# A change to a kernel

A Trainium2 kernel in raw Bass. Each change is traced through the code before it is run; then its result is given, and at the end why.

## The inputs

From the reference program:

~~~python
kernel_name = 'mk_early_fusion_d1_tok_img1024_r4_bdf444'
~~~

The reference program's inputs, by name, type and shape:

~~~text
x: float32 [64, 3, 84, 84]
txt: float32 [64, 77, 256]
L0_tok_pixel_masks: float32 [4, 1, 168, 168]
L0_tok_conv_w: float32 [256, 3, 14, 14]
L0_tok_class_emb: float32 [256]
L0_tok_la_ln_q_g: float32 [256]
L0_tok_la_ln_q_b: float32 [256]
L0_tok_la_wq: float32 [256, 256]
L0_tok_la_ln_kv_g: float32 [256]
L0_tok_la_ln_kv_b: float32 [256]
L0_tok_la_wkv: float32 [256, 512]
L0_tok_la_proj_w: float32 [256, 256]
L0_tok_la_proj_b: float32 [256]
L0_tok_ga_ln_q_g: float32 [256]
L0_tok_ga_ln_q_b: float32 [256]
L0_tok_ga_wq: float32 [256, 256]
L0_tok_ga_ln_kv_g: float32 [256]
L0_tok_ga_ln_kv_b: float32 [256]
L0_tok_ga_wkv: float32 [256, 512]
L0_tok_ga_proj_w: float32 [256, 256]
L0_tok_ga_proj_b: float32 [256]
L0_tok_mod_w: float32 [256, 256]
L0_tok_mod_b: float32 [256]
L0_attn_w_qkv: float32 [768, 256]
L0_attn_b_qkv: float32 [768]
L0_attn_w_out: float32 [256, 256]
L0_attn_b_out: float32 [256]
L0_ffn_w_gate: int32 [768, 256]
L0_ffn_w_up: int32 [768, 256]
L0_ffn_w_down: int32 [256, 768]
~~~

## The kernel

This version passes the check below. Parts that the changes do not touch are left out, as marked.

~~~python
import math
from contextlib import ExitStack
import concourse.bass as bass
from concourse import mybir
F32 = mybir.dt.float32
F32R = mybir.dt.float32r
I32 = mybir.dt.int32
ALU = mybir.AluOpType
ACT = mybir.ActivationFunctionType
AX = mybir.AxisListType
P = 128
C = 256
CK = C // P
B = 64
H8, DH = 8, 32
WIN = 9
NW = 4
RT = B * NW // P
NT = RT * WIN
KP, KN = 118, 5
PATCH = 3 * 14 * 14
KL = PATCH - KP * (KN - 1)
TOK_SCALE = C ** -0.5
LN_EPS = 1e-5
TXT = 77
S = NW + 1 + TXT
T = B * S
NH, HD = 16, 16
HID = 768
HK = HID // P
G = 8
NG = B // G
TG = G * S
HALF = TG // 2
SH = G // 2
ROWS = [0, 128, 256, 384, 512, TG - P]
NR = len(ROWS)
PAIR = 2 * S
SC = NH * S
VD = HD + 1
VS = 32
VW = (NH - 1) * VD + VS
COS_EPS = 1e-7
POWER = -3.2
HALF_PI = 1.5707963267948966
# ... lines 46 to 48 left out
SCALE_Q = 1.0 / 127.0
LN_EXP = "natural_log_exp_and_others"
SIG_ATAN = "sigmoid_and_others"
class Names:
    def __init__(self, nc, stack):
        self.nc, self.stack = nc, stack
    def sb(self, name, *shape, dt=F32):
        return self.stack.enter_context(self.nc.sbuf_tensor(name, [P, *shape], dt))
    def sem(self, name):
        return self.stack.enter_context(self.nc.semaphore(name))
class Weights:
    def __init__(self, mem):
# ... lines 61 to 70 left out
        self.gu_lo = mem.sb("w_gate_up_lo", CK, 2 * HID, dt=F32R)
        self.d = mem.sb("w_down", HK, C)
def tokenizer(nc, a, w, ps, h_all):
    with ExitStack() as stack:
# ... lines 75 to 79 left out
        gu_float = gu_int.bitcast(F32)
        d_int = ints[:, CK * 2 * HID:CK * 2 * HID + HK * C].rearrange("p (k n) -> p k n", k=HK)
        used = [CK * 2 * HID + HK * C]
        def late(*shape):
            n = math.prod(shape)
            view = patches[:].rearrange("p k n -> p (k n)")[:, used[0]:used[0] + n]
            used[0] += n
            assert used[0] <= KN * NT * P
            names = "abc"[:len(shape)]
            spec = f"p ({' '.join(names)}) -> p {' '.join(names)}"
            return view.rearrange(spec, **dict(zip(names[:-1], shape[:-1])))
# ... lines 91 to 162 left out
        def cols(bank, c, n):
            return ps[:, bank, c:c + n]
        @block.sync
        def _(sync):
            def patch_load(j):
                c0, c1 = j * WIN * P, (j + 1) * WIN * P
                sync.dma_start(patches[0:KP, 0:KN - 1, c0:c1],
                               a["patches"][0:KP * (KN - 1), c0:c1].rearrange("(k p) n -> p k n", p=KP)
                               ).then_inc(patches_loaded[j], 16)
                sync.dma_start(patches[0:KL, KN - 1, c0:c1], a["patches"][KP * (KN - 1):PATCH, c0:c1]
                               ).then_inc(patches_loaded[j], 16)
# ... lines 174 to 242 left out
            def rsqrt(dst, var, got, n, done):
                act.wait_ge(got, n)
                act.activation(dst, var, ACT.Ln, bias=LN_EPS).then_inc(act_step, 1)
                act_count[0] += 1
                act.wait_ge(act_step, act_count[0])
                act.activation(dst, dst, ACT.Exp, scale=-0.5).then_inc(done, 1)
            def evac_pe(t):
                act.wait_ge(conv_done, t + 1)
                act.activation(pe[:, t, :], cols(t % 4, 0, C), ACT.Copy).then_inc(pe_ready, 1)
            def evac_kv(t):
                act.wait_ge(kv_done, t + 1)
                act.activation(kv[:, t, :], cols(6 + t % 2, 0, 2 * C), ACT.Copy).then_inc(kv_ready, 1)
# ... lines 255 to 287 left out
        def _(dve):
            count = [0]
            def link(ins):
                count[0] += 1
                ins.then_inc(dve_step, 1)
                dve.wait_ge(dve_step, count[0])
            def step(ins):
                count[0] += 1
                ins.then_inc(dve_step, 1)
            def stats(st_, mv_, x, done):
                link(dve.bn_stats(st_, x))
                dve.bn_aggr(mv_, st_).then_inc(done, 1)
            def patch_stats(j):
                for t in range(j * WIN, (j + 1) * WIN):
                    dve.wait_ge(pe_ready, t + 1)
                    step(dve.bn_stats(st[:, t, :], pe[:, t, :]))
                dve.wait_ge(dve_step, count[0])
                for t in range(j * WIN, (j + 1) * WIN):
                    last = dve.bn_aggr(mv[:, t, :], st[:, t, :])
                    step(last) if t < (j + 1) * WIN - 1 else last.then_inc(mv_ready, 1)
            def patch_hats(j):
                dve.wait_ge(rstd_ready, j + 1)
                dve.wait_ge(mv_ready, j + 1)
                for t in range(j * WIN, (j + 1) * WIN):
                    dve.tensor_scalar(hat[:, t, :], pe[:, t, :], mv[:, t, 0:1], rstd[:, t:t + 1],
                                      ALU.subtract, ALU.mult).then_inc(hat_done, 1)
            def window_mean(j):
                link(dve.tensor_reduce(red[:, j, :], pe[:, j * WIN:(j + 1) * WIN, :].rearrange("p n c -> p c n"),
                                       AX.X, ALU.add))
                link(dve.tensor_scalar(red[:, j, :], red[:, j, :], 1.0 / WIN, None, ALU.mult))
                stats(rst[:, j, :], rmv[:, j, :], red[:, j, :], red_mv_ready)
            def gained(dst, bank, c0, gb):
                for c in range(CK):
                    ins = dve.tensor_scalar(dst[:, c, :], cols(bank, c0 + c * P, P), gains[:, gb, c:c + 1],
                                            gains[:, gb + 1, c:c + 1], ALU.mult, ALU.add)
                    if c < CK - 1:
                        step(ins)
                return ins
            def kvT_tile(t):
                dve.wait_ge(tr_done, t + 1)
                if t >= 4:
                    dve.wait_ge(kv_done, t - 3)
                gained(kvT[:, t % 4], 4 + t % 2, 0, 2).then_inc(kvT_ready, 1)
# ... lines 331 to 420 left out
        def _(pe_):
            def conv(t):
                pe_.wait_ge(patches_loaded[t // WIN], 32)
                if t >= 4:
                    pe_.wait_ge(pe_ready, t - 3)
                for k in range(KN):
                    kk = KP if k < KN - 1 else KL
                    last = pe_.matmul(cols(t % 4, 0, C), patches[0:kk, k, t * P:(t + 1) * P], conv_w[0:kk, k, :],
                                      start=(k == 0), stop=(k == KN - 1))
                last.then_inc(conv_done, 1)
            def transposes(bank, c0, src, done):
                for c in range(CK):
                    last = pe_.transpose(cols(bank, c0 + c * P, P), src[:, c * P:(c + 1) * P], w.ident[:])
                last.then_inc(done, 1)
            def tr(t):
                pe_.wait_ge(hat_done, t + 1)
                if t >= 2:
                    pe_.wait_ge(kvT_ready, t - 1)
                transposes(4 + t % 2, 0, hat[:, t, :], tr_done)
            def product(out, lhsT, rhs, done, bias=None, m=P):
                extra = [] if bias is None else bias
                for c in range(CK):
                    last = pe_.matmul(out, lhsT[:, c, :], rhs[:, c, :], start=(c == 0),
                                      stop=(c == CK - 1 and not extra))
                for n, r in enumerate(extra):
                    last = pe_.matmul(out, ones[0:1, 0:m], rows[0:1, r, :], start=False, stop=(n == len(extra) - 1))
                last.then_inc(done, 1)
            def kv_tile(t):
                pe_.wait_ge(kvT_ready, t + 1)
                if t >= 2:
                    pe_.wait_ge(kv_ready, t - 1)
                product(cols(6 + t % 2, 0, 2 * C), kvT[:, t % 4], wkv, kv_done)
# ... lines 453 to 513 left out
def transformer(nc, a, w, ps, h_all, out):
    with ExitStack() as stack:
        mem = Names(nc, stack)
        sb, sem = mem.sb, mem.sem
        h_in = sb("h_in", NR, C)
        h_bias = sb("h_bias", NR, C)
        h2 = sb("h2", NR, C)
        x1, x2 = h_in, h_in
        x1T = sb("x1T", CK, TG)
        x2T, x2T_lo = sb("x2T", CK, TG, dt=F32R), sb("x2T_lo", CK, TG, dt=F32R)
        stats = sb("stats", NR, 6)
        mv1, mv2 = sb("mv1", NR, 2), sb("mv2", NR, 2)
        rstd1, rstd2 = sb("rstd1", NR), sb("rstd2", NR)
        qT, qT_lo = sb("qT", CK, 2, TG, dt=F32R), sb("qT_lo", CK, 2, TG, dt=F32R)
        kT, kT_lo = sb("kT", CK, TG, dt=F32R), sb("kT_lo", CK, TG, dt=F32R)
        raw = sb("qk_raw", 3, HALF)
        sq = sb("sq", 2, HALF)
        inv = sb("inv_norm", 2, HALF)
        vw_all = sb("v_weighted", G, VW)
        vw = vw_all[:, :, 0:NH * VD].rearrange("p s (h d) -> p s h d", d=VD)
# ... lines 534 to 538 left out
        o = sb("o", 2, C)
        oT = sb("oT", CK, TG)
        hid = sb("hidden", HK, TG)
        sig = sb("sigmoid", 2, HALF)
        act_gate = sig
        h_loaded, hr_loaded = sem("h_loaded"), sem("hr_loaded")
        hb_ready = sem("hb_ready")
        mv1_ready, mv2_ready = sem("mv1_ready"), sem("mv2_ready")
        rstd1_ready, rstd2_ready = sem("rstd1_ready"), sem("rstd2_ready")
        x1_ready, x2_ready = sem("x1_ready"), sem("x2_ready")
        x1_tr, x2_tr = sem("x1_tr"), sem("x2_tr")
        x1T_ready, x2T_ready = sem("x1T_ready"), sem("x2T_ready")
        x2_high = sem("x2_high")
        v_done, v_ready = sem("v_done"), sem("v_ready")
        qk_done, sq_ready, raw_ready = sem("qk_done"), sem("sq_ready"), sem("raw_ready")
        n2_done, n2_ln, inv_ready = sem("n2_done"), sem("n2_ln"), sem("inv_ready")
        unit_ready, hi_ready = sem("unit_ready"), sem("hi_ready")
        q_lo_ready, k_lo_ready = sem("q_lo_ready"), sem("k_lo_ready")
        s_done, clip_ready = sem("s_done"), sem("clip_ready")
        ln_ready, x_ready = sem("ln_ready"), sem("x_ready")
        tanh_ready, atan_ready = sem("tanh_ready"), sem("atan_ready")
        ln_g, a_ready = sem("ln_g"), sem("a_ready")
        mass_ready, rm_ready, vw_ready = sem("mass_ready"), sem("rm_ready"), sem("vw_ready")
        pv_done, outT_ready, out_tr = sem("pv_done"), sem("outT_ready"), sem("out_tr")
        osum_ready, orec_ready, o_ready = sem("osum_ready"), sem("orec_ready"), sem("o_ready")
        pad_ready = sem("pad_ready")
        o_tr = sem("o_tr")
        oT_ready = sem("oT_ready")
        op_done, h2_ready = sem("op_done"), sem("h2_ready")
        gu_done, sig_ready = sem("gu_done"), sem("sig_ready")
        gate_ready, hid_ready = sem("gate_ready"), sem("hid_ready")
        down_done, y_ready = sem("down_done"), sem("y_ready")
        stored = sem("stored")
        rstd_ln = sem("rstd_ln")
        block = stack.enter_context(nc.Block())
        HV = G // 2
        UNITS = 2 * HK
        STEPS_AT = [[], [("logs", 0)], [("logs", 1)],
                    [("logs", 2), ("set", SIG_ATAN), ("tanh", 0)],
                    [("atan", 0), ("set", LN_EXP), ("logs", 3)],
                    [("ln", 0), ("logs", 4)], [("exp", 0), ("logs", 5)], [("logs", 6)]]
        ANGLES_AT = {-1: (1, "tanh"), 1: (2, "tanh"), 3: (3, "tanh"), 5: (1, "atan"), 7: (2, "atan"), 9: (3, "atan")}
        POWERS = [(1, "ln"), (1, "exp"), (2, "ln"), (3, "ln"), (2, "exp"), (3, "exp")]
        MASS_AT = {0: 1, 1: 2, 3: 3}
        X2_AT = 5
        OUT_ON_DVE = {0, 1}
        V_AT = {4: 0, 5: 1, 6: 2, 7: 3}
        DOWN_AT = {-1: (0,), 0: (1,), 1: (2,), 2: (3,), 3: (4,), 4: (5,)}
        JOBS = []
        for s in range(-1, G + 1):
            if 0 <= s < G:
                JOBS.append(("pv", s, 0, outT_ready, G, s))
                JOBS.append(("out", s, 0, o_ready, G, s))
            if s > 0:
                JOBS.append(("oT", s - 1, 0, oT_ready, G, s - 1))
            JOBS += [("down", t, -1, y_ready, NR, t) for t in DOWN_AT.get(s, ())]
            if s in V_AT:
                JOBS.append(("v", V_AT[s], 1, v_ready, 4, V_AT[s]))
        JOBS += [("x1T", n, 2, x1T_ready, 3, n) for n in range(3)]
        JOBS += [("qk", (kind, u), 2, raw_ready if kind == "proj" else n2_ln, 8, u) for kind, u in QK_ORDER]
        JOBS += [("x2T", n, 0, x2T_ready, 3, n) for n in range(3)]
        JOBS += [("gu", (kind, u), 0, gate_ready if kind == "gate" else hid_ready, UNITS, u)
                 for u in range(UNITS) for kind in ("gate", "up")]
        assert len(JOBS) % 4 == 0
        NUMBER = {(j[0], j[1]): n for n, j in enumerate(JOBS)}
        def claim(eng, it, before, now, stage, which):
            n = NUMBER[stage, which]
            bank, back, offs = 4 + n % 4, 0, now
            n -= 4
            while True:
                if n < 0:
                    if back:
                        return bank
                    n, back, offs = n + len(JOBS), 1, before
                _, _, off, read, per, i = JOBS[n]
                if off in offs:
                    eng.wait_ge(read, (it + off - back) * per + i + 1)
                    return bank
                n -= 4
        def bank(b, n, rows=P, c=0):
            return ps[0:rows, b, c:c + n]
        def iterate(eng, body):
            every = {-1, 0, 1, 2}
            body(-2, set(), {2})
            body(-1, {2}, {1, 2})
            body(0, {1, 2}, {0, 1, 2})
            with eng.Fori(1, NG - 2) as it:
                body(it, every, every)
            body(NG - 2, every, {-1, 0, 1})
            body(NG - 1, {-1, 0, 1}, {-1, 0})
            body(NG, {-1, 0}, {-1})
        def unit_place(u, q, k, e=0):
            f, hf = UNIT_OF[u]
            cols = slice(hf * HALF, (hf + 1) * HALF)
            return q[:, f, e, cols] if f < CK else k[:, f - CK, cols]
        @block.sync
        def _(sync):
            rows_in = h_all.rearrange("b s c -> (b s) c")
            rows_out = out.rearrange("b s c -> (b s) c")
            def part(rows, g):
                return rows[g * TG:(g + 1) * TG] if isinstance(g, int) else rows[bass.ds(g * TG, TG)]
            def load(dst, g, done):
                rows = part(rows_in, g)
                sync.dma_start(dst[:, 0:NR - 1, :],
                               rows[0:P * (NR - 1)].rearrange("(t p) c -> p t c", p=P)).then_inc(done, 16)
                sync.dma_start(dst[:, NR - 1, :], rows[TG - P:TG]).then_inc(done, 16)
            def body(it, before, now):
                if 2 in now:
                    if 2 in before:
                        sync.wait_ge(x1_tr, (it + 2) * 3)
                    if 0 in before:
                        sync.wait_ge(x2_tr, (it - 1) * 3 + 3)
                    load(h_in, it + 2, h_loaded)
                if -1 in now:
                    sync.wait_ge(y_ready, it * NR)
                    dst = part(rows_out, it - 1)
                    sync.dma_start(dst[0:P * (NR - 1)].rearrange("(t p) c -> p t c", p=P), h2[:, 0:NR - 1, :]
                                   ).then_inc(stored, 16)
                    rest = TG - P * (NR - 1)
                    sync.dma_start(dst[P * (NR - 1):TG], h2[P - rest:P, NR - 1, :]).then_inc(stored, 16)
                if 1 in now:
                    if 0 in now:
                        sync.wait_ge(h2_ready, (it + 1) * NR)
                    load(h_bias, it + 1, hr_loaded)
            iterate(sync, body)
            sync.wait_ge(stored, 32 * NG)
        @block.gpsimd
        def _(pool):
            pool.memset(vw_all[:, :, NH * VD:VW], 0.0).then_inc(pad_ready, 1)
            def scale_values(it, k):
                pool.wait_ge(rm_ready, it * HV + k + 1)
                for s in (2 * k, 2 * k + 1):
                    last = pool.tensor_tensor(vw[0:S, s, :, 0:HD], vw[0:S, s, :, 0:HD],
                                              vw[0:S, s, :, HD:VD].to_broadcast([S, NH, HD]), ALU.mult)
                last.then_inc(vw_ready, 1)
            def difference(g, s):
                pool.wait_ge(ln_ready, g * G + s + 1)
                pool.tensor_tensor(sc[0:S, s, :], lnp[0:S, s % 2, :], sc[0:S, s, :], ALU.subtract).then_inc(x_ready, 1)
            def add_bias(it):
                pool.wait_ge(hr_loaded, 32 * (it + 1))
                pool.tensor_tensor(h_bias[:], h_bias[:], w.out_bias[:].unsqueeze(1).to_broadcast([P, NR, C]), ALU.add
                                   ).then_inc(hb_ready, 1)
            def body(it, before, now):
                for s in range(G):
                    if 0 in now and s in MASS_AT:
                        scale_values(it, MASS_AT[s])
                    if 0 in now and s == 4:
                        add_bias(it)
                    if 1 in now and s:
                        difference(it + 1, s - 1)
                if 1 in now:
                    difference(it + 1, G - 1)
                for u in range(4, 8 if 2 in now else 0):
                    pool.wait_ge(hi_ready, (it + 2) * 8 + u + 1)
                    pool.tensor_tensor(unit_place(u, qT_lo, kT_lo), raw[:, u % 3, :], unit_place(u, qT, kT),
                                       ALU.subtract).then_inc(k_lo_ready, 1)
                if 1 in now:
                    scale_values(it + 1, 0)
            iterate(pool, body)
        @block.scalar
        def _(act):
            def rstd_order(it, which):
                if isinstance(it, int) and it < 0:
                    return it + 3
                if isinstance(it, int) and it > NG - 3:
                    return NG + it + 1
                return 2 * it + 2 + which
            def rstd(dst, mv, got, g, done, order):
                act.wait_ge(got, g + 1)
                act.activation(dst[:], mv[:, :, 1], ACT.Ln, bias=LN_EPS).then_inc(rstd_ln, 1)
                act.wait_ge(rstd_ln, order)
                act.activation(dst[:], dst[:], ACT.Exp, scale=-0.5).then_inc(done, 1)
            def logs(it, s):
                act.wait_ge(clip_ready, it * 2 * G + 2 * s + 2)
                if s >= 2:
                    act.wait_ge(x_ready, it * G + s - 1)
                act.activation(lnp[0:S, s % 2, :], sc[0:S, s, :], ACT.Ln, bias=1.0)
                act.activation(sc[0:S, s, :], sc[0:S, s, :], ACT.Ln, bias=1.0, scale=-1.0).then_inc(ln_ready, 1)
            def qk_raw(g, u):
                f, hf = UNIT_OF[u]
                b = 4 + NUMBER["qk", ("proj", u)] % 4
                act.wait_ge(qk_done, g * 8 + u + 1)
                if u >= 2:
                    act.wait_ge(n2_done, g * 8 + u - 1)
                act.activation(sq[:, u % 2, :], bank(b, HALF), ACT.Square, bias=w.q_bias[:, f:f + 1]
                               ).then_inc(sq_ready, 1)
                if u >= 3:
                    act.wait_ge(q_lo_ready if u < 7 else k_lo_ready, g * 4 + (u - 3) % 4 + 1)
                act.activation(raw[:, u % 3, :], bank(b, HALF), ACT.Identity, bias=w.q_bias[:, f:f + 1]
                               ).then_inc(raw_ready, 1)
            def qk_norm(g, u):
                b = 4 + NUMBER["qk", ("norm", u)] % 4
                act.wait_ge(n2_done, g * 8 + u + 1)
                if u >= 2:
                    act.wait_ge(unit_ready, g * 8 + u - 1)
                act.activation(inv[:, u % 2, :], bank(b, HALF), ACT.Ln, bias=N2_BIAS, scale=N2_SCALE
                               ).then_inc(n2_ln, 1)
                act.wait_ge(n2_ln, g * 8 + u + 1)
                act.activation(inv[:, u % 2, :], inv[:, u % 2, :], ACT.Exp, bias=N2_SHIFT, scale=-0.5
                               ).then_inc(inv_ready, 1)
            def two(k):
                return sc[0:S, 2 * k:2 * k + 2, :]
            def angle(g, k, step):
                if step == "tanh":
                    act.wait_ge(x_ready, g * G + 2 * k + 2)
                    act.activation(two(k), two(k), ACT.Tanh, scale=0.25).then_inc(tanh_ready, 1)
                else:
                    act.wait_ge(tanh_ready, g * HV + k + 1)
                    act.activation(two(k), two(k), ACT.Arctan).then_inc(atan_ready, 1)
            def sigmoid(g, u):
                b = 4 + NUMBER["gu", ("gate", u)] % 4
                act.wait_ge(gu_done, g * UNITS + u + 1)
                if u >= 2:
                    act.wait_ge(gate_ready, g * UNITS + u - 1)
                act.activation(sig[:, u % 2, :], bank(b, HALF), ACT.Sigmoid).then_inc(sig_ready, 1)
            def power(g, k, step):
                if step == "ln":
                    act.wait_ge(atan_ready, g * HV + k + 1)
                    act.activation(two(k), two(k), ACT.Ln, bias=1.0 + HALF_PI, scale=-2.0).then_inc(ln_g, 1)
                else:
                    act.wait_ge(ln_g, g * HV + k + 1)
                    act.activation(two(k), two(k), ACT.Exp, scale=POWER).then_inc(a_ready, 1)
            def out_turned(it, s):
                act.wait_ge(o_tr, it * G + s + 1)
                act.activation(oT[:, :, s * S:(s + 1) * S],
                               bank(4 + NUMBER["oT", s] % 4, CK * S).rearrange("p (c n) -> p c n", c=CK), ACT.Copy
                               ).then_inc(oT_ready, 1)
            def weighted_out(it, s):
                act.wait_ge(pv_done, it * G + s + 1)
                act.activation(outT[:, s % 2, :], bank(4 + NUMBER["pv", s] % 4, NH * S // 4), ACT.Copy
                               ).then_inc(outT_ready, 1)
            def body(it, before, now):
                if now == {2}:
                    act.preload_act_table_set(LN_EXP)
                for s in range(G):
                    if 0 in now and s not in OUT_ON_DVE:
                        weighted_out(it, s)
                    if s == 2 and 2 in now:
                        rstd(rstd1, mv1, mv1_ready, it + 2, rstd1_ready, rstd_order(it, 1))
                    for step, n in STEPS_AT[s] if 1 in now else ():
                        if step == "logs":
                            logs(it + 1, n)
                        elif step == "set":
                            act.preload_act_table_set(n)
                        elif step in ("tanh", "atan"):
                            angle(it + 1, n, step)
                        else:
                            power(it + 1, n, step)
                    if 0 in now and s:
                        out_turned(it, s - 1)
                if 1 in now:
                    logs(it + 1, G - 1)
                if 0 in now:
                    out_turned(it, G - 1)
                    if 2 not in now:
                        rstd(rstd2, mv2, mv2_ready, it, rstd2_ready, rstd_order(it, 2))
                for u in range(8 if 2 in now else 0):
                    qk_raw(it + 2, u)
                    if u:
                        qk_norm(it + 2, u - 1)
                    if u == X2_AT - 1 and 0 in now:
                        rstd(rstd2, mv2, mv2_ready, it, rstd2_ready, rstd_order(it, 2))
                if 2 in now:
                    qk_norm(it + 2, 7)
                if now & {0, 1}:
                    act.preload_act_table_set(SIG_ATAN)
                for u in range(-1, UNITS):
                    if u >= 0 and 0 in now:
                        sigmoid(it, u)
                    if 1 in now and u in ANGLES_AT:
                        angle(it + 1, *ANGLES_AT[u])
                if 1 in now:
                    act.preload_act_table_set(LN_EXP)
                    for k, step in POWERS:
                        power(it + 1, k, step)
            iterate(act, body)
        @block.vector
        def _(dve):
            def moments(h, mv, done):
                for t in range(NR):
                    last = dve.bn_stats(stats[:, t, :], h[:, t, :])
                dve.drain()
                for t in range(NR):
                    last = dve.bn_aggr(mv[:, t, :], stats[:, t, :])
                last.then_inc(done, 1)
            def moments1(g):
                dve.wait_ge(h_loaded, 32 * (g + 1))
                moments(h_in, mv1, mv1_ready)
            def moments2(g):
                dve.wait_ge(h2_ready, NR * (g + 1))
                moments(h2, mv2, mv2_ready)
            def turned2(g):
                for n in range(3):
                    b = 4 + NUMBER["x2T", n] % 4
                    if n < CK:
                        places = [(slice(0, 4 * P), bank(b, 4 * P), n)]
                    else:
                        tail = bank(b, 4 * P).rearrange("p (c n) -> p c n", c=CK)
                        rest = TG - 5 * P
# ... lines 838 to 847 left out
            def normalise(x, h, mv, rs, mv_got, rs_got, g, done):
                dve.wait_ge(mv_got, g + 1)
                dve.wait_ge(rs_got, g + 1)
                for t in range(NR):
                    dve.tensor_scalar(x[:, t, :], h[:, t, :], mv[:, t, 0:1], rs[:, t:t + 1],
                                      ALU.subtract, ALU.mult).then_inc(done, 1)
            def turned(xT, stage, tr, ready, g):
                for n in range(3):
                    b = 4 + NUMBER[stage, n] % 4
                    dve.wait_ge(tr, g * 3 + n + 1)
                    if n < CK:
                        dve.tensor_copy(xT[:, n, 0:4 * P], bank(b, 4 * P)).then_inc(ready, 1)
                    else:
                        tail = bank(b, 4 * P).rearrange("p (c n) -> p c n", c=CK)
                        rest = TG - 5 * P
                        dve.tensor_copy(xT[:, :, 4 * P:5 * P], tail[:, :, 0:P])
                        dve.tensor_copy(xT[:, :, 5 * P:TG], tail[:, :, 2 * P - rest:2 * P]).then_inc(ready, 1)
            def values(it, k):
                b = 4 + NUMBER["v", k] % 4
                dve.wait_ge(v_done, it * 4 + k + 1)
                for i in range(2):
                    last = dve.tensor_tensor(vw[0:S, 2 * k + i, :, 0:HD],
                                             bank(b, C, S, i * C).rearrange("p (h d) -> p h d", d=HD),
                                             w.v_bias[0:S].rearrange("p (h d) -> p h d", d=HD), ALU.add)
                last.then_inc(v_ready, 1)
            def clip(g, s, q):
                dve.wait_ge(s_done, g * 2 * G + 2 * s + q + 1)
                dve.tensor_scalar(sc[0:S, s, 4 * PAIR * q:4 * PAIR * (q + 1)].rearrange("p (b n) -> p b n", b=2),
                                  ps[0:S, 2 * q:2 * q + 2, 0:2 * PAIR], -1.0 + COS_EPS, 1.0 - COS_EPS,
                                  ALU.max, ALU.min).then_inc(clip_ready, 1)
            def qk_unit(g, u):
                dve.wait_ge(inv_ready, g * 8 + u + 1)
                dve.wait_ge(raw_ready, g * 8 + u + 1)
                dve.scalar_tensor_tensor(out=raw[:, u % 3, :], in0=inv[:, u % 2, :], scalar=1e12,
                                         in1=raw[:, u % 3, :], op0=ALU.min, op1=ALU.mult).then_inc(unit_ready, 1)
            def qk_high(g, u):
                dve.wait_ge(unit_ready, g * 8 + u + 1)
                if u < 4:
                    for e in range(2):
                        last = dve.tensor_scalar(unit_place(u, qT, kT, e), raw[:, u % 3, :], w.head_row[:, e:e + 1],
                                                 None, ALU.mult)
                else:
                    last = dve.tensor_copy(unit_place(u, qT, kT), raw[:, u % 3, :])
                last.then_inc(hi_ready, 1)
            def q_low(g, u):
                dve.wait_ge(hi_ready, g * 8 + u + 1)
                for e in range(2):
                    last = dve.scalar_tensor_tensor(
                        out=unit_place(u, qT_lo, kT_lo, e), in0=raw[:, u % 3, :], scalar=w.head_row[:, e:e + 1],
                        in1=unit_place(u, qT, kT, e), op0=ALU.mult, op1=ALU.subtract)
                last.then_inc(q_lo_ready, 1)
            def mlp_unit(g, u):
                j, hf = u % HK, u // HK
                dve.wait_ge(sig_ready, g * UNITS + u + 1)
                dve.tensor_tensor(act_gate[:, u % 2, :], bank(4 + NUMBER["gu", ("gate", u)] % 4, HALF),
                                  sig[:, u % 2, :], ALU.mult).then_inc(gate_ready, 1)
                dve.wait_ge(gate_ready, g * UNITS + u + 1)
                dve.tensor_tensor(hid[:, j, hf * HALF:(hf + 1) * HALF],
                                  bank(4 + NUMBER["gu", ("up", u)] % 4, HALF), act_gate[:, u % 2, :], ALU.mult
                                  ).then_inc(hid_ready, 1)
            def result(g, t):
                dve.wait_ge(down_done, g * NR + t + 1)
                dve.tensor_tensor(h2[:, t, :], bank(4 + NUMBER["down", t] % 4, C), h2[:, t, :], ALU.add
                                  ).then_inc(y_ready, 1)
            def key_mass(it, k):
                dve.wait_ge(a_ready, it * HV + k + 1)
                dve.wait_ge(v_ready, it * 4 + k + 1)
                dve.tensor_reduce(mass[0:S, k % 2, :], sc[0:S, 2 * k:2 * k + 2, :].rearrange("p s (h q) -> p (s h) q", q=S),
                                  AX.X, ALU.add).then_inc(mass_ready, 1)
                dve.wait_ge(mass_ready, it * HV + k + 1)
                dve.reciprocal(vw[0:S, 2 * k:2 * k + 2, :, HD], mass[0:S, k % 2, :].rearrange("p (s h) -> p s h", h=NH)
                               ).then_inc(rm_ready, 1)
            def weighted_out(it, s):
                dve.wait_ge(pv_done, it * G + s + 1)
                dve.tensor_copy(outT[:, s % 2, :], bank(4 + NUMBER["pv", s] % 4, NH * S // 4)).then_inc(outT_ready, 1)
            def head_out(it, s):
                pv = bank(4 + NUMBER["out", s] % 4, NH * VS, S).rearrange("p (h d) -> p h d", d=VS)
                dve.wait_ge(out_tr, it * G + s + 1)
                dve.tensor_scalar(osum[0:S, s % 2, :], pv[:, :, HD], 1e-12, None, ALU.max).then_inc(osum_ready, 1)
                dve.wait_ge(osum_ready, it * G + s + 1)
                dve.reciprocal(osum[0:S, s % 2, :], osum[0:S, s % 2, :]).then_inc(orec_ready, 1)
                dve.wait_ge(orec_ready, it * G + s + 1)
                if s >= 2:
                    dve.wait_ge(o_tr, it * G + s - 1)
                dve.tensor_tensor(o[0:S, s % 2, :].rearrange("p (h d) -> p h d", d=HD), pv[:, :, 0:HD],
                                  osum[0:S, s % 2, :].unsqueeze(2).to_broadcast([S, NH, HD]), ALU.mult
                                  ).then_inc(o_ready, 1)
            def residual(it, t, before):
                dve.wait_ge(op_done, it * NR + t + 1)
                if t == 0:
                    dve.wait_ge(hb_ready, it + 1)
                    if 0 in before:
                        dve.wait_ge(stored, 32 * it)
                dve.tensor_tensor(h2[:, t, :], bank(t % 4, C), h_bias[:, t, :], ALU.add).then_inc(h2_ready, 1)
            def body(it, before, now):
                out_, score, proj = 0 in now, 1 in now, 2 in now
                down = -1 in now
                for t in DOWN_AT[-1] if down else ():
                    result(it - 1, t)
                if proj:
                    if not out_:
                        moments1(it + 2)
                for s in range(G):
                    if out_ and s in OUT_ON_DVE:
                        weighted_out(it, s)
                    if score:
                        clip(it + 1, s, 0)
                    if out_:
                        head_out(it, s)
                    if score:
                        clip(it + 1, s, 1)
                    if out_ and s in MASS_AT:
                        key_mass(it, MASS_AT[s])
                    for t in DOWN_AT.get(s, ()) if down else ():
                        result(it - 1, t)
                    if score and s in V_AT:
                        values(it + 1, V_AT[s])
                    if proj and out_ and s == 1:
                        moments1(it + 2)
                    if proj and s == 6:
                        normalise(x1, h_in, mv1, rstd1, mv1_ready, rstd1_ready, it + 2, x1_ready)
                if out_:
                    for t in range(NR):
                        residual(it, t, before)
                if proj:
                    turned(x1T, "x1T", x1_tr, x1T_ready, it + 2)
                if out_:
                    moments2(it)
                    if not proj:
                        normalise(x2, h2, mv2, rstd2, mv2_ready, rstd2_ready, it, x2_ready)
                if proj:
                    for u in range(8):
                        if out_ and u == X2_AT:
                            normalise(x2, h2, mv2, rstd2, mv2_ready, rstd2_ready, it, x2_ready)
                        qk_unit(it + 2, u)
                        qk_high(it + 2, u)
                        if u < 4:
                            q_low(it + 2, u)
                if out_:
                    turned2(it)
                if score:
                    key_mass(it + 1, 0)
                if out_:
                    for u in range(UNITS):
                        mlp_unit(it, u)
            iterate(dve, body)
        @block.tensor
        def _(pe):
            def values(it, k, before, now):
                b = claim(pe, it, before, now, "v", k)
                if k == 0:
                    pe.wait_ge(x1T_ready, 3 * (it + 2))
                for i in range(2):
                    c0 = (2 * k + i) * S
                    for c in range(CK):
                        last = pe.matmul(bank(b, C, S, i * C), x1T[:, c, c0:c0 + S], w.v[:, c, :],
                                         start=(c == 0), stop=(c == CK - 1))
                last.then_inc(v_done, 1)
            def scores(it, s, q, before):
                g = it + 1
                if s == 0 and q == 0:
                    pe.wait_ge(hi_ready, 8 * (g + 1))
                    pe.wait_ge(q_lo_ready, 4 * (g + 1))
                    pe.wait_ge(k_lo_ready, 4 * (g + 1))
                    if 0 in before:
                        pe.wait_ge(h2_ready, it * NR)
                if s:
                    pe.wait_ge(clip_ready, g * 2 * G + 2 * (s - 1) + q + 1)
                at = slice(s * S, (s + 1) * S)
                for r in (2 * q, 2 * q + 1):
                    rows = slice(32 * r, 32 * r + 32)
                    for c in range(CK):
                        for n, (k_, q_) in enumerate(((kT, qT), (kT, qT_lo), (kT_lo, qT))):
                            last = pe.matmul(bank(r, PAIR, S, c * PAIR), k_[rows, c, at], q_[rows, c, :, at],
                                             start=(n == 0), stop=(n == 2))
                last.then_inc(s_done, 1)
            def turn(it, x, ready, stage, tr, g, before, now):
                for n in range(3):
                    b = claim(pe, it, before, now, stage, n)
                    if n == 0:
                        pe.wait_ge(ready, g * NR + 4)
                    if n == 2:
                        pe.wait_ge(ready, g * NR + NR)
                    parts = [(t, n) for t in range(4)] if n < CK else [(t, c) for c in range(CK) for t in (4, 5)]
                    for i, (t, c) in enumerate(parts):
                        last = pe.transpose(bank(b, P, P, i * P), x[:, t, c * P:(c + 1) * P], w.ident[:])
                    last.then_inc(tr, 1)
            def qk(it, before, now):
                g = it + 2
                pe.wait_ge(x1T_ready, 3 * g + 2)
                for kind, u in QK_ORDER:
                    b = claim(pe, it, before, now, "qk", (kind, u))
                    f, hf = UNIT_OF[u]
                    if (kind, u) == ("proj", 1):
                        pe.wait_ge(x1T_ready, 3 * (g + 1))
                    if kind == "proj":
                        for c in range(CK):
                            last = pe.matmul(bank(b, HALF), w.qk[:, c, f * P:(f + 1) * P],
                                             x1T[:, c, hf * HALF:(hf + 1) * HALF], start=(c == 0), stop=(c == CK - 1))
                        last.then_inc(qk_done, 1)
                    else:
                        pe.wait_ge(sq_ready, g * 8 + u + 1)
                        pe.matmul(bank(b, HALF), w.head_sum[:], sq[:, u % 2, :], start=True, stop=True
                                  ).then_inc(n2_done, 1)
            def gate_up(it, u, before, now):
                j, hf = u % HK, u // HK
                if j == 0:
                    pe.wait_ge(x2T_ready, 3 * it + 2 + hf)
                for i, kind in enumerate(("gate", "up")):
                    b = claim(pe, it, before, now, "gu", (kind, u))
                    feats, toks = slice(i * HID + j * P, i * HID + (j + 1) * P), slice(hf * HALF, (hf + 1) * HALF)
                    terms = [(w_, x_, c) for c in range(CK) for w_, x_ in ((w.gu, x2T), (w.gu_lo, x2T), (w.gu, x2T_lo))]
                    for n, (w_, x_, c) in enumerate(terms):
                        last = pe.matmul(bank(b, HALF), w_[:, c, feats], x_[:, c, toks],
                                         start=(n == 0), stop=(n == len(terms) - 1))
                last.then_inc(gu_done, 1)
            def down(it, t, before, now):
                b = claim(pe, it, before, now, "down", t)
                if t == 0:
                    pe.wait_ge(hid_ready, UNITS * (it - 1) + HK)
                elif t == HALF // P:
                    pe.wait_ge(hid_ready, UNITS * it)
                for k in range(HK):
                    last = pe.matmul(bank(b, C), hid[:, k, ROWS[t]:ROWS[t] + P], w.d[:, k, :],
                                     start=(k == 0), stop=(k == HK - 1))
                last.then_inc(down_done, 1)
            def weighted(it, s, before, now):
                b = claim(pe, it, before, now, "pv", s)
                if s == 0 and isinstance(it, int) and it == 0:
                    pe.wait_ge(pad_ready, 1)
                if s % 2 == 0:
                    pe.wait_ge(vw_ready, it * HV + s // 2 + 1)
                for h in range(NH):
                    i = h % 4
                    last = pe.matmul(ps[VS * i:VS * (i + 1), b, (h // 4) * S:(h // 4 + 1) * S],
                                     vw_all[0:S, s, h * VD:h * VD + VS], sc[0:S, s, h * S:(h + 1) * S],
                                     start=True, stop=True)
                last.then_inc(pv_done, 1)
            def turn_back(it, s, before, now):
                b = claim(pe, it, before, now, "out", s)
                pe.wait_ge(outT_ready, it * G + s + 1)
                for n in range(NH // 4):
                    last = pe.transpose(bank(b, P, S, n * P), outT[:, s % 2, n * S:(n + 1) * S], w.ident[:])
                last.then_inc(out_tr, 1)
            def turn_o(it, s, before, now):
                b = claim(pe, it, before, now, "oT", s)
                pe.wait_ge(o_ready, it * G + s + 1)
                for c in range(CK):
                    last = pe.transpose(bank(b, S, P, c * S), o[0:S, s % 2, c * P:(c + 1) * P],
                                        w.ident[0:S, 0:S])
                last.then_inc(o_tr, 1)
            def project(it, t, now):
                pe.wait_ge(oT_ready, it * G + -(-(ROWS[t] + P) // S))
                if t >= 4:
                    pe.wait_ge(h2_ready, it * NR + t - 3)
                elif t == 0 and 1 in now:
                    pe.wait_ge(clip_ready, (it + 2) * 2 * G)
                for c in range(CK):
                    last = pe.matmul(bank(t % 4, C), oT[:, c, ROWS[t]:ROWS[t] + P], w.out[:, c, :],
                                     start=(c == 0), stop=(c == CK - 1))
                last.then_inc(op_done, 1)
            def body(it, before, now):
                for s in range(-1, G):
                    if s >= 0 and 0 in now:
                        weighted(it, s, before, now)
                    if s >= 0 and 1 in now:
                        scores(it, s, 0, before)
                    if s >= 0 and 0 in now:
                        turn_back(it, s, before, now)
                        if s:
                            turn_o(it, s - 1, before, now)
                    if s >= 0 and 1 in now:
                        scores(it, s, 1, before)
                    for t in DOWN_AT.get(s, ()) if -1 in now else ():
                        down(it, t, before, now)
                    if s in V_AT and 1 in now:
                        values(it, V_AT[s], before, now)
                if 0 in now:
                    turn_o(it, G - 1, before, now)
                    for t in range(NR):
                        project(it, t, now)
                if 2 in now:
                    turn(it, x1, x1_ready, "x1T", x1_tr, it + 2, before, now)
                    qk(it, before, now)
                if 0 in now:
                    turn(it, x2, x2_ready, "x2T", x2_tr, it, before, now)
                    for u in range(UNITS):
                        gate_up(it, u, before, now)
            iterate(pe, body)
UNIT_OF = [(f, hf) for f in range(2 * CK) for hf in range(2)]
QK_ORDER = [("proj", 0)] + [x for u in range(1, 8) for x in (("proj", u), ("norm", u - 1))] + [("norm", 7)]
def program(nc, a, out):
    h_all = nc.dram_tensor("tokens", [B, S, C], F32).ap()
    with ExitStack() as stack:
        mem = Names(nc, stack)
        w = Weights(mem)
        ps = stack.enter_context(nc.psum_tensor("ps", [P, 8, 512], F32))
        tokenizer(nc, a, w, ps, h_all)
        transformer(nc, a, w, ps, h_all, out)
def kernel(**inputs):
    import concourse.bacc as bacc
    import numpy as np
    from concourse.bass_utils import run_bass_kernel_spmd
    x = {n.removeprefix("L0_").removeprefix("tok_").removeprefix("attn_").removeprefix("ffn_"): np.asarray(v)
         for n, v in inputs.items()}
    order = [c * 8 + 2 * r + e for r in range(4) for c in range(CK) for e in range(2)]
    feats = np.array([h * HD + d for h in order for d in range(HD)])
    px = x["x"].reshape(B, 3, 2, 3, 14, 2, 3, 14).transpose(1, 4, 7, 2, 3, 6, 5, 0)
    data = {
        "patches": px.reshape(PATCH, NT * P),
        "conv_w": x["conv_w"].reshape(C, PATCH).T,
        "txt": x["txt"],
        "w_qk": x["w_qkv"][0:2 * C].T, "b_qk": x["b_qkv"][0:2 * C].reshape(2 * CK, P).T,
        "w_v": x["w_qkv"][2 * C:][feats].T, "b_v": x["b_qkv"][2 * C:][feats],
        "w_out": x["w_out"][:, feats].T, "b_out": x["b_out"],
        "w_gate": x["w_gate"].T, "w_up": x["w_up"].T, "w_down": x["w_down"].T,
        "ident": np.eye(P, dtype=np.float32),
        "pick": np.tile(np.eye(B, dtype=np.float32), (2, 1)),
        "head_sum": np.kron(np.eye(P // HD, dtype=np.float32), np.ones((HD, HD), np.float32)),
        "head_row": np.repeat(np.tile(np.eye(2, dtype=np.float32), (P // HD // 2, 1)), HD, axis=0),
    }
    gains = [x[f"{part}_ln_{side}_{kind}"] for part in ("la", "ga") for side in ("q", "kv") for kind in ("g", "b")]
    data["gains"] = np.stack(gains).reshape(8, CK, P).transpose(2, 0, 1)
    data["rows"] = np.stack([x["la_proj_b"], x["mod_b"], x["ga_proj_b"], x["class_emb"]])[None]
# ... lines 1172 to 1175 left out
    for n, v in data.items():
        v = np.ascontiguousarray(v)
        arrays["in_" + n] = v
        aps[n] = nc.dram_tensor("in_" + n, v.shape, mybir.dt.from_np(v.dtype), kind="ExternalInput").ap()
    out = nc.dram_tensor("out", [B, S, C], F32, kind="ExternalOutput").ap()
# ... lines 1181 to 1184 left out
~~~

## The check

Each version is built for the chip and then run in the instruction-level simulator with its race detector on. The run must end, and the outputs must be finite and agree with the reference within bounds. A version can fail by a data race, a semaphore race, a deadlock, NaN or inf, wrong values, a read of memory that it has not written, or a refusal by the build. The simulator fills memory that was never written with NaN and refuses most reads of bytes that still belong to an earlier tile. The race detector takes semaphore waits and drains, with what follows from them, as order. Queue order serves between TensorE's matmuls and transposes, except in the row-tile case below; on another engine it does not order a compute instruction's write after an earlier compute instruction's read, whatever the distance. It also counts as data races, when nothing orders them, two engines on one PSUM bank and 32-partition quadrant, reads included; two matmuls from different row tiles of one tiling mode into one bank and quadrant; and two Pool instructions in which different Q7 cores both read or both write the same 16 partitions, the cores being counted from each operand's start partition. A wait on an engine's compute instruction covers its earlier compute instructions. Most reads of SBUF or PSUM bytes last written under another tensor's name are refused, padding included.

## Change 1, to the kernel above

~~~diff
--- before.py
+++ after.py
@@ -582,18 +582,26 @@
         MASS_AT = {0: 1, 1: 2, 3: 3}
         X2_AT = 5
         OUT_ON_DVE = {0, 1}
-        V_AT = {4: 0, 5: 1, 6: 2, 7: 3}
-        DOWN_AT = {-1: (0,), 0: (1,), 1: (2,), 2: (3,), 3: (4,), 4: (5,)}
+        FILL = {(-1, 1): [("down", 0, 0)], (0, 0): [("down", 0, 1)], (0, 1): [("down", 1, 0)], (1, 0): [("down", 1, 1)],
+                (1, 1): [("down", 2, 0)], (2, 0): [("down", 2, 1)], (2, 1): [("v", 0, 1)], (3, 0): [("down", 3, 0)],
+                (3, 1): [("down", 3, 1)], (4, 0): [("down", 4, 0)], (4, 1): [("v", 1, 1)], (5, 0): [("down", 4, 1)],
+                (5, 1): [("down", 5, 0)], (6, 0): [("down", 5, 1)], (6, 1): [("v", 2, 1)], (7, 1): [("v", 3, 1)]}
         JOBS = []
-        for s in range(-1, G + 1):
-            if 0 <= s < G:
-                JOBS.append(("pv", s, 0, outT_ready, G, s))
-                JOBS.append(("out", s, 0, o_ready, G, s))
-            if s > 0:
+        def fill_jobs(s, q):
+            for kind, i, half in FILL.get((s, q), ()):
+                if kind == "down" and half == 0:
+                    JOBS.append(("down", i, -1, y_ready, NR, i))
+                elif kind == "v":
+                    JOBS.append(("v", i, 1, v_ready, 4, i))
+        fill_jobs(-1, 1)
+        for s in range(G):
+            JOBS.append(("pv", s, 0, outT_ready, G, s))
+            fill_jobs(s, 0)
+            JOBS.append(("out", s, 0, o_ready, G, s))
+            if s:
                 JOBS.append(("oT", s - 1, 0, oT_ready, G, s - 1))
-            JOBS += [("down", t, -1, y_ready, NR, t) for t in DOWN_AT.get(s, ())]
-            if s in V_AT:
-                JOBS.append(("v", V_AT[s], 1, v_ready, 4, V_AT[s]))
+            fill_jobs(s, 1)
+        JOBS.append(("oT", G - 1, 0, oT_ready, G, G - 1))
         JOBS += [("x1T", n, 2, x1T_ready, 3, n) for n in range(3)]
         JOBS += [("qk", (kind, u), 2, raw_ready if kind == "proj" else n2_ln, 8, u) for kind, u in QK_ORDER]
         JOBS += [("x2T", n, 0, x2T_ready, 3, n) for n in range(3)]
@@ -942,8 +950,12 @@
             def body(it, before, now):
                 out_, score, proj = 0 in now, 1 in now, 2 in now
                 down = -1 in now
-                for t in DOWN_AT[-1] if down else ():
-                    result(it - 1, t)
+                def filled(s, q):
+                    for kind, i, half in FILL.get((s, q), ()):
+                        if kind == "down" and half and down:
+                            result(it - 1, i)
+                        elif kind == "v" and score:
+                            values(it + 1, i)
                 if proj:
                     if not out_:
                         moments1(it + 2)
@@ -952,16 +964,14 @@
                         weighted_out(it, s)
                     if score:
                         clip(it + 1, s, 0)
+                    filled(s, 0)
                     if out_:
                         head_out(it, s)
                     if score:
                         clip(it + 1, s, 1)
                     if out_ and s in MASS_AT:
                         key_mass(it, MASS_AT[s])
-                    for t in DOWN_AT.get(s, ()) if down else ():
-                        result(it - 1, t)
-                    if score and s in V_AT:
-                        values(it + 1, V_AT[s])
+                    filled(s, 1)
                     if proj and out_ and s == 1:
                         moments1(it + 2)
                     if proj and s == 6:
@@ -1061,16 +1071,17 @@
                         last = pe.matmul(bank(b, HALF), w_[:, c, feats], x_[:, c, toks],
                                          start=(n == 0), stop=(n == len(terms) - 1))
                 last.then_inc(gu_done, 1)
-            def down(it, t, before, now):
-                b = claim(pe, it, before, now, "down", t)
-                if t == 0:
+            def down(it, t, half, before, now):
+                b = claim(pe, it, before, now, "down", t) if half == 0 else 4 + NUMBER["down", t] % 4
+                if t == 0 and half == 0:
                     pe.wait_ge(hid_ready, UNITS * (it - 1) + HK)
-                elif t == HALF // P:
+                elif t == HALF // P and half == 0:
                     pe.wait_ge(hid_ready, UNITS * it)
-                for k in range(HK):
+                for k in range(half * HK // 2, (half + 1) * HK // 2):
                     last = pe.matmul(bank(b, C), hid[:, k, ROWS[t]:ROWS[t] + P], w.d[:, k, :],
                                      start=(k == 0), stop=(k == HK - 1))
-                last.then_inc(down_done, 1)
+                if half:
+                    last.then_inc(down_done, 1)
             def weighted(it, s, before, now):
                 b = claim(pe, it, before, now, "pv", s)
                 if s == 0 and isinstance(it, int) and it == 0:
@@ -1107,21 +1118,26 @@
                                      start=(c == 0), stop=(c == CK - 1))
                 last.then_inc(op_done, 1)
             def body(it, before, now):
-                for s in range(-1, G):
-                    if s >= 0 and 0 in now:
+                def fill(s, q):
+                    for kind, i, half in FILL.get((s, q), ()):
+                        if kind == "down" and -1 in now:
+                            down(it, i, half, before, now)
+                        elif kind == "v" and 1 in now:
+                            values(it, i, before, now)
+                fill(-1, 1)
+                for s in range(G):
+                    if 0 in now:
                         weighted(it, s, before, now)
-                    if s >= 0 and 1 in now:
+                    if 1 in now:
                         scores(it, s, 0, before)
-                    if s >= 0 and 0 in now:
+                    fill(s, 0)
+                    if 0 in now:
                         turn_back(it, s, before, now)
                         if s:
                             turn_o(it, s - 1, before, now)
-                    if s >= 0 and 1 in now:
+                    if 1 in now:
                         scores(it, s, 1, before)
-                    for t in DOWN_AT.get(s, ()) if -1 in now else ():
-                        down(it, t, before, now)
-                    if s in V_AT and 1 in now:
-                        values(it, V_AT[s], before, now)
+                    fill(s, 1)
                 if 0 in now:
                     turn_o(it, G - 1, before, now)
                     for t in range(NR):
~~~

### Trace

1. Hunks in order.
 - Hunk 1: `V_AT` and `DOWN_AT` go; `FILL` places halves of `down` and the `v` jobs at slots `(s, q)`. `JOBS` is rebuilt, so `NUMBER` and banks `4 + n % 4` change.
 - Hunks 2 and 3: on VectorE, `filled(s, q)` runs `result` at the second half and `values` at a v slot.
 - Hunk 4: PE `down` takes `half`. It claims only at half 0, runs three `k` steps per half, and increments `down_done` only at half 1.
 - Hunk 5: PE `body` calls `fill(-1, 1)`, `fill(s, 0)` between `scores(.., 0, ..)` and `turn_back`, and `fill(s, 1)` last in the step.

2. Numbers from the new loop.
 - `fill_jobs(-1, 1)`: down0=0.
 - s=0: pv0=1, out0=2, down1=3.
 - s=1: pv1=4, out1=5, oT0=6, down2=7.
 - s=2: pv2=8, out2=9, oT1=10, v0=11.
 - s=3: pv3=12, down3=13, out3=14, oT2=15.
 - s=4: pv4=16, down4=17, out4=18, oT3=19, v1=20.
 - s=5: pv5=21, out5=22, oT4=23, down5=24.
 - s=6: pv6=25, out6=26, oT5=27, v2=28.
 - s=7: pv7=29, out7=30, oT6=31, v3=32. Then oT7=33.
 - x1T 34..36, qk 37..52, x2T 53..55, gu 56..79.
 The total is 80, so `assert len(JOBS) % 4 == 0` holds.

3. Does PE issue claims in the number order? In PE `body`, step s issues `weighted`, `fill(s, 0)`, `turn_back`, `turn_o(s - 1)`, `fill(s, 1)`. That is pv, fill, out, oT, fill, exactly the order of the loop that builds `JOBS`. `turn_o(it, G - 1)` follows as 33. The orders agree.

4. Splitting the accumulation. Half 0 runs k=0,1,2 with `start=(k == 0)`; half 1 runs k=3,4,5 with `stop=(k == HK - 1)`. The bank is the same in both, `4 + NUMBER["down", t] % 4`. Per the Trainium skill's PSUM page, a first matmul clears the written bits of its whole bank in the quadrants it writes, so another group must not start in that bank between halves. `scores` uses banks 0..3 only. For banks 4..7 the question is whether job n+4 is issued between the halves of job n.

5. Each pair is tested.
 - down0 (0): half 0 at (-1,1), half 1 at (0,0). Only pv0 (1) lies between; the next user is 4. Clear.
 - down1 (3): half 1 at (1,0). Only pv1 (4) between; the next user is 7. Clear.
 - down2 (7): half 1 at (2,0). Only pv2 (8) between. Clear.
 - down3 (13): half 0 at (3,0), half 1 at (3,1). 14 and 15 between; the next user is 17. Clear.
 - down4 (17): half 0 at (4,0), half 1 at (5,0). Between them come out4 (18), oT3 (19), v1 (20) and pv5 (21). 21 = 17 + 4, and both fall on bank 4 + 1 = 5.
 - down5 (24): half 1 at (6,0). Only pv6 (25) between; the next user is 28. Clear.

6. What does pv5 wait for? `weighted(it, 5)` begins with `claim(pe, it, before, now, "pv", 5)`. There n=21, then `n -= 4` gives 17, and `JOBS[17]` is `("down", 4, -1, y_ready, NR, 4)`. With -1 in `now`, the claim emits `eng.wait_ge(read, (it + off - back) * per + i + 1)`, that is `y_ready >= (it - 1) * 6 + 5`.

7. Who brings `y_ready` there? Only `result` increments it, once per tile, in the order t=0..5. The fifth increment for group it-1 comes from `result(it - 1, 4)`, which does `dve.wait_ge(down_done, g * NR + t + 1)`, so `down_done >= (it - 1) * 6 + 5`. On PE that fifth increment is `if half: last.then_inc(down_done, 1)` in `down(it, 4, 1, ..)`, called by `fill(5, 0)`. In PE `body`, `fill(5, 0)` comes after `weighted(it, 5, ..)` and `scores(it, 5, 0, ..)`. PE holds at the claim, and the instruction that would free it lies behind it in the same program. Could the sequencer run past the wait? The Trainium skill's TensorE page gives matmuls program order and pulls only weight loads ahead, so it could not reach half 1.

8. First body in which it bites.
 - `body(-2, set(), {2})` and `body(-1, {2}, {1, 2})` have no pv.
 - `body(0, {1, 2}, {0, 1, 2})` has no -1 in `now`. The claim of pv5 skips 17 and 13 and stops at out2 (9): `o_ready >= 3`, produced by `head_out(0, 2)` at DVE s=2. It is met.
 - The Fori body with it=1 has -1 in `every`. pv5 waits for `y_ready >= 5`. `result(0, 0..3)` have given 4 by then: DVE runs them at (0,0), (1,0), (2,0), (3,1). `down_done` stands at 4, and the fifth needs `down(1, 4, 1)`. `y_ready` stays at 4.

9. Does anything earlier on the path to it=1, s=5 stop first?
 - pv1 (4) waits for `y_ready` of down0: `result(0, 0)` at DVE (0,0) needs half 1 at PE (0,0), ahead of pv1. Met.
 - down2 (7) waits for down1: half 1 at (1,0), `result` at DVE (1,0). Met.
 - v0 (11) waits for down2, finished at (2,0). Met.
 - down4 (17) waits for down3 (13): half 1 at PE (3,1), `result(0, 3)` at DVE (3,1). Met.
 - In body(-1), v2 (28) reaches v1 (20): `v_ready >= 2`, given at DVE (4,1). v3 (32) reaches v2. Met.

10. Early `values` writes. v0 now lands at s=2 and writes `vw` slots 0 and 1. PE issues v0 after pv0 and pv1, and DVE waits for `v_done`, which covers both reads. v1 at (4,1) writes slots 2,3 after pv3; v2 writes 4,5 after pv5; v3 writes 6,7 after pv7. Pool's scaling of slots 0 and 1 precedes pv0 through `vw_ready`. `key_mass(it, 3)` at s=3 needs `v_ready >= it*4+4`, already reached in the previous body. No race appears here.

11. hid and h2. down0 half 0 waits for `hid_ready >= UNITS * (it - 1) + HK` and down3 half 0 for `UNITS * it`; each half 1 follows its half 0 on PE. The last `result(it - 1, 5)` at (6,0) precedes `residual(it, ..)` on DVE, and `stored` waits stand unchanged. Nothing fails there before step 8's point.

12. Weighing. The only fault found is certain on every schedule: at it=1, PE waits in pv5's claim for `y_ready >= 5`, DVE waits for `down_done >= 5`, and the increment sits behind PE's own wait. All earlier bodies run clean by the printed lines. The forecast is a deadlock in the first trip of the Fori loop.

Verdict before the run: it deadlocks (chance of passing: 2 in 100).

### Result

The version deadlocked.

~~~text
DeadlockException: Deadlock detected!
simulate(): machine quiescent with 44 timeline(s) still parked — deadlock:
  core 0 I-1095: parked on SemWait { wait: SyncWait { sync_type: semaphore, id: 199, ant_name: Some("ln_ready"), wait_mode: sem_ge_reg, wait_value: None, wait_reg: Some("Pool_tmp_1092") }, receive_overhead_ns: 35 }
  core 0 I-1698: parked on SemWait { wait: SyncWait { sync_type: semaphore, id: 208, ant_name: Some("pv_done"), wait_mode: sem_ge_reg, wait_value: None, wait_reg: Some("Activation_tmp_1695") }, receive_overhead_ns: 8 }
  core 0 I-2856: parked on SemWait { wait: SyncWait { sync_type: semaphore, id: 197, ant_name: Some("s_done"), wait_mode: sem_ge_reg, wait_value: None, wait_reg: Some("DVE_tmp_2853") }, receive_overhead_ns: 7 }
  core 0 I-5090: parked on SemWait { wait: SyncWait { sync_type: semaphore, id: 224, ant_name: Some("y_ready"), wait_mode: sem_ge_reg, wait_value: None, wait_reg: Some("PE_tmp_5087") }, receive_overhead_ns: 29 }
[cut]
~~~

## Trying a fix

Steps 5 to 8 found it. I-5090, parked on `y_ready` through `PE_tmp_5087`, matches pv5's claim on down4; the printed wait has no value and the list is cut. Half 1 of down4 must precede pv5, so it trades slots with v1, and every job keeps its place in the scheme.

~~~diff
--- before.py
+++ after.py
@@ -585,5 +585,5 @@
         FILL = {(-1, 1): [("down", 0, 0)], (0, 0): [("down", 0, 1)], (0, 1): [("down", 1, 0)], (1, 0): [("down", 1, 1)],
                 (1, 1): [("down", 2, 0)], (2, 0): [("down", 2, 1)], (2, 1): [("v", 0, 1)], (3, 0): [("down", 3, 0)],
-                (3, 1): [("down", 3, 1)], (4, 0): [("down", 4, 0)], (4, 1): [("v", 1, 1)], (5, 0): [("down", 4, 1)],
+                (3, 1): [("down", 3, 1)], (4, 0): [("down", 4, 0)], (4, 1): [("down", 4, 1)], (5, 0): [("v", 1, 1)],
                 (5, 1): [("down", 5, 0)], (6, 0): [("down", 5, 1)], (6, 1): [("v", 2, 1)], (7, 1): [("v", 3, 1)]}
         JOBS = []
~~~

Now pv5 is job 20 and v1 job 21; all others keep their numbers and the count stays 80. Between down4's halves come only jobs 18 and 19. v1 claims down4, whose `result` runs at (4, 1); pv6 claims v1, whose `values` runs at (5, 0). v1 still follows pv3, so `vw` slots 2 and 3 are free. The remaining risk is a race that the deadlock hid in the untested later steps. Chance of passing: 91 in 100.

The patched version passed the check.

The pass confirms that the traded slots break the cycle, and the check found no second fault behind it; the patched version was not run on a chip. The patch cures the fault, and down 4 still runs in halves, now at (4, 0) and (4, 1). "every job keeps its place in the scheme" is false: pv5 and v1 swap numbers and banks. "must precede pv5" holds only while pv5 is job 21.

## Why change 1 failed

The deciding rule comes from the code: a claim must not wait for a job whose second half is issued later on PE. `JOBS` counts a down job once, at `half == 0`, while its `down_done` increment comes at `if half:`. Before the change, `down` ran from its claim to `down_done` in one call, so no other job could fall between. A chip would hang too: the Trainium skill's page on debugging hangs names unsatisfiable semaphore waits as a cause.

The trace in hindsight. The forecast of a deadlock was right. Steps 5 to 8 decided it.

Step 12 is false in "DVE waits for `down_done >= 5`": `clip(it + 1, s, 0)` precedes `filled(s, 0)`, so DVE stops at `s_done` ≥ 2·16 + 2·5 + 1 = 43, as the parked `s_done` wait agrees. The cycle still closes, through `scores(it, 5, 0, before)`, which PE never reaches.

Step 11 is false in "down3 half 0 for `UNITS * it`": S = 82, TG = 656, HALF = 328, and `HALF // P` = 2, so down 2 carries that wait.

The first result settles that PE stops at a `y_ready` wait; the pass of the patched version, which changes only the two slots, bears out that it was pv 5's claim.

To carry over. When an accumulation that owns a rotating bank is split across slots, number the jobs and check that its last part, which signals completion, is issued before the next job with the same number modulo the count of rotating banks, here 4, claims the bank.
